# A change to a kernel

A Trainium2 kernel in Tile for eight cores. Each change is traced through the code before it is run; then its result is given, and at the end why.

## The inputs

From the reference program:

~~~python
kernel_name = 'mk_seq_postln_d1_jaxref_r4_49c945'
_drawn_inputs = setup_float32
def setup_float32(seed: int=0):
    np.random.seed(seed)
    _w = jnp.asarray
    def _L0_attn_setup():
        import jax, jax.numpy as jnp
        import numpy as np
        DIM_MODEL = 512
        DQK = 64
        DV = 64
        NUM_HEADS = 32
        NUM_GROUPS = 8
        H_PER_G = NUM_HEADS // NUM_GROUPS
        ROPE_THETA = 10000.0
        RMS_EPS = 1e-06
        def _rope(x):
            d = x.shape[-1]
            s = x.shape[-2]
            inv_freq = 1.0 / ROPE_THETA ** (jnp.arange(0, d, 2, dtype=jnp.float32) / d)
            ang = jnp.arange(s, dtype=jnp.float32)[:, None] * inv_freq[None, :]
            cos, sin = (jnp.cos(ang), jnp.sin(ang))
            x1, x2 = (x[..., :d // 2], x[..., d // 2:])
            return jnp.concatenate([x1 * cos - x2 * sin, x2 * cos + x1 * sin], axis=-1)
        key = jax.random.key(0)
        k1, k2, k3 = jax.random.split(key, 3)
        b, s = (2, 512)
        concat = NUM_HEADS * DQK + NUM_GROUPS * (DQK + DV)
        x = jax.random.normal(k1, (b, s, DIM_MODEL), dtype=jnp.float32)
        w_in = jax.random.normal(k2, (concat, DIM_MODEL), dtype=jnp.float32) * DIM_MODEL ** (-0.5)
        w_out = jax.random.normal(k3, (DIM_MODEL, NUM_HEADS * DV), dtype=jnp.float32) * (NUM_HEADS * DV) ** (-0.5)
        rms_w = jnp.ones((DIM_MODEL,), dtype=jnp.float32)
        return {'x': x, 'w_in': w_in, 'w_out': w_out, 'rms_w': rms_w}
    _L0_attn_in = _L0_attn_setup()
    def _L0_ffn_setup():
        import jax, jax.numpy as jnp
        import numpy as np
        def ternary_quantize(t, threshold, scale):
            return jnp.where(t > threshold, scale, jnp.where(t < -threshold, -scale, 0.0)).astype(t.dtype)
        key = jax.random.key(0)
        k1, k2, k3 = jax.random.split(key, 3)
        B, S, D = (4, 1024, 512)
        x = jax.random.normal(k1, (B, S, D), dtype=jnp.float32)
        weight = jax.random.normal(k2, (D, D), dtype=jnp.float32) * 0.02
        rram_variation = jax.random.normal(k3, (D, D), dtype=jnp.float32) * 0.05
        return {'x': x, 'weight': weight, 'rram_variation': rram_variation}
    _L0_ffn_in = _L0_ffn_setup()
    _d = {'L0_attn_x': _L0_attn_in['x'], 'L0_attn_w_in': _L0_attn_in['w_in'], 'L0_attn_w_out': _L0_attn_in['w_out'], 'L0_attn_rms_w': _L0_attn_in['rms_w'], 'L0_ffn_weight': _L0_ffn_in['weight'], 'L0_ffn_rram_variation': _L0_ffn_in['rram_variation']}
    _x0 = _d['L0_attn_x']
    _d['L0_attn_x'] = jax.random.normal(jax.random.fold_in(jax.random.key(0), 1), (2, 1024, 512), dtype=_x0.dtype)
    del _x0
    return _d
def setup_float32(seed=0):
    import zlib
    import numpy as np
    out = dict(_drawn_inputs(seed))
    spreads = {'L0_attn_rms_w': (1.0, 0.2)}
    factors = {}
    for name, (base, spread) in spreads.items():
        noise = np.random.default_rng([zlib.crc32(name.encode()), seed]).standard_normal(out[name].shape)
        drawn = base * np.exp(spread * noise) if base else spread * noise
        out[name] = jnp.asarray(drawn.astype(out[name].dtype))
    for name, factor in factors.items():
        out[name] = (out[name] * factor).astype(out[name].dtype)
    return out
def setup_inputs():
    return {k: jnp.asarray(v).astype(jnp.bfloat16) for k, v in setup_float32(0).items()}
~~~

## The kernel

This version passes the check below.

~~~python
import numpy as np
import ml_dtypes
from concourse import mybir, bass
from concourse.libnrt import (PhysicalAddress, get_dma_mask_from_physical, logical_to_physical_core_id)
ET = mybir.EngineType
SAFE = 1e18
AF = mybir.ActivationFunctionType
OP = mybir.AluOpType
BF = mybir.dt.bfloat16
F32 = mybir.dt.float32
bf16 = ml_dtypes.bfloat16
def input_shard_spec():
    return {
        "L0_attn_x": ("core_a", None, None),
        "L0_attn_w_out": (None, ("core_b", "hbm")),
    }
def _peer(arm, r):
    lg = arm.logical - arm.logical % 8 + r
    ph = logical_to_physical_core_id(lg, arm.node_id_4, trn_type="TRN2")
    pa = PhysicalAddress.from_phys(ph, node_id=arm.node_id_4)
    return pa, get_dma_mask_from_physical(int(arm) % 128, ph)
def _pick(mask, lo, n):
    e = [k for k in range(16) if mask >> k & 1]
    return sum(1 << k for k in e[lo:lo + n])
def _tables():
    d, s = 64, 1024
    inv = 1.0 / 10000.0 ** (np.arange(0, d, 2, dtype=np.float32) / d)
    ang = np.arange(s, dtype=np.float32)[:, None] * inv[None, :].astype(np.float32)
    cos, sin = np.cos(ang).T, np.sin(ang).T
    c = np.concatenate([cos] * 4, 0)
    sn = np.concatenate([-sin, sin, -sin, sin], 0)
    ident = np.eye(128, dtype=np.float32)
    rot = np.zeros((128, 128), np.float32)
    for m in range(128):
        rot[m ^ 32, m] = 1.0
    half = (np.arange(128)[:, None] // 64 == np.arange(128)[None, :] // 64).astype(np.float32)
    pair = 0.25 * (np.arange(128)[:, None] % 32 == np.arange(128)[None, :] % 32)
    return c.astype(bf16), sn.astype(bf16), np.concatenate([ident, rot, 2 * ident, half], 1).astype(bf16), pair.astype(np.float32)
def kernel(tc, ins, outs):
    nc = tc.nc
    x, w_in, w_out = ins["L0_attn_x"], ins["L0_attn_w_in"], ins["L0_attn_w_out"]
    rms_w, fw, fv = ins["L0_attn_rms_w"], ins["L0_ffn_weight"], ins["L0_ffn_rram_variation"]
    out = outs[0]
    tcos, tsin, tmat, tpair = _tables()
    dcos = nc.inline_tensor(tcos, name="tcos")
    dsin = nc.inline_tensor(tsin, name="tsin")
    dmat = nc.inline_tensor(tmat, name="tmat")
    dpair = nc.inline_tensor(tpair, name="tpair")
    def mm(o, l, r, start, stop):
        nc.tensor.matmul(o, lhsT=l, rhs=r, start=start, stop=stop, skip_group_check=True)
    with (
        tc.tile_pool(name="const", bufs=1) as cp,
        tc.tile_pool(name="work", bufs=2) as wp,
        tc.tile_pool(name="psS", bufs=2, space=bass.MemoryType.PSUM) as psS,
        tc.tile_pool(name="psO", bufs=2, space=bass.MemoryType.PSUM) as psO,
        tc.tile_pool(name="psM", bufs=2, space=bass.MemoryType.PSUM) as psM,
        tc.manual_schedule(engines={ET.PE, ET.Activation, ET.SP, ET.Pool, ET.DVE}),
    ):
        xT = cp.tile([128, 4, 1024], BF, name="xT")
        wraw = cp.tile([128, 4, 768], BF, name="wraw")
        rw = cp.tile([128, 4], BF, name="rw")
        mats = cp.tile([128, 512], BF, name="mats")
        ident, rotm, ident2, half = (mats[:, i * 128:(i + 1) * 128] for i in range(4))
        cosT = cp.tile([128, 1024], BF, name="cosT")
        sinT = cp.tile([128, 1024], BF, name="sinT")
        x0 = cp.tile([128, 2, 512], BF, name="x0")
        nc.scalar.dma_start(out=mats[:], in_=dmat[:, :])
        nc.scalar.dma_start(out=x0[:], in_=x[0, 0:256, :].rearrange("(j p) m -> p j m", p=128))
        sq4 = nc.sync.partition_id() % 4
        nc.sync.dma_start_transpose(out=wraw[:, :, 512:640], in_=w_in[bass.ds(sq4 * 128 + 2048, 128), :])
        nc.sync.dma_start_transpose(out=wraw[:, :, 0:512], in_=w_in[bass.ds(sq4 * 512, 512), :])
        nc.sync.dma_start_transpose(out=wraw[:, :, 640:768], in_=w_in[bass.ds(sq4 * 128 + 2560, 128), :])
        nc.scalar.dma_start(out=rw[:], in_=rms_w[:].rearrange("(k p) -> p k", p=128))
        nc.scalar.dma_start(out=cosT[:, 0:256], in_=dcos[:, 0:256])
        nc.scalar.dma_start(out=sinT[:, 0:256], in_=dsin[:, 0:256])
        nc.scalar.preload_act_table_set("natural_log_exp_and_others")
        for b in range(1, 4):
            nc.sync.dma_start_transpose(out=xT[:, :, b * 256:(b + 1) * 256], in_=x[0, b * 256:(b + 1) * 256, :])
        nc.sync.dma_start(out=cosT[:, 256:1024], in_=dcos[:, 256:1024])
        nc.sync.dma_start(out=sinT[:, 256:1024], in_=dsin[:, 256:1024])
        woT = cp.tile([128, 4, 512], BF, name="woT")
        fT = cp.tile([128, 4, 512], BF, name="fT")
        vT = cp.tile([128, 4, 512], BF, name="vT")
        nc.sync.dma_start_transpose(out=woT[:], in_=w_out[:, :])
        nc.sync.dma_start_transpose(out=fT[:], in_=fw[:, :])
        nc.sync.dma_start_transpose(out=vT[:], in_=fv[:, :])
        pair = cp.tile([128, 128], F32, name="pair")
        xres = [cp.tile([128, 128 if e == 2 else 512], BF, name=f"xres{e}") for e in range(3)]
        def load_res():
            nc.sync.dma_start(out=pair[:], in_=dpair[:, :])
            nc.sync.dma_start(out=xres[0][:], in_=x[0, bass.ds(sq4 * 128, 128), :])
            for t in range(3):
                nc.sync.dma_start(out=xres[1][32 * t:32 * t + 32, :], in_=x[0, bass.ds(sq4 * 32 + 512 + 128 * t, 32), :])
            for o in range(4):
                nc.sync.dma_start(out=xres[2][32 * o:32 * o + 32, :],
                                  in_=x[0, bass.ds(sq4 * 32 + 896, 32), o * 128:(o + 1) * 128])
        eps6 = cp.tile([128, 1], F32, name="eps6")
        nc.vector.memset(eps6[:], 1e-6)
        eps5 = cp.tile([128, 1], F32, name="eps5")
        nc.vector.memset(eps5[:], 1e-5)
        ln33 = cp.tile([128, 1], F32, name="ln33")
        nc.vector.memset(ln33[:], float(np.log(0.33)))
        ones = cp.tile([128, 128], BF, name="ones")
        nc.vector.memset(ones[:], 1.0)
        zeros = cp.tile([128, 512], BF, name="zeros")
        nc.vector.memset(zeros[:], 0.0)
        v1 = cp.tile([128, 8, 2, 65], BF, name="v1")
        nc.vector.memset(v1[:, :, :, 64:65], 1.0)
        rcv = [cp.tile([128, 4, 128 if e == 2 else 512], BF, name=f"rcv{e}") for e in range(3)]
        g = [cp.tile([128, (8, 6, 2)[e], 512], BF, name=f"g{e}") for e in range(3)]
        wT = cp.tile([128, 6, 4, 128], BF, name="wT")
        qk = cp.tile([128, 5, 1024], BF, name="qk")
        ob = cp.tile([128, 8, 512], BF, name="ob")
        oT = cp.tile([128, 4, 1024], BF, name="oT")
        wfT = cp.tile([128, 4, 512], BF, name="wfT")
        rb, cs, s4s, qss, qrs = {}, {}, {}, {}, {}
        def clear(e):
            nc.gpsimd.memset(g[e][:], 0.0)
        def scale_w(f):
            if f in (0, 5):
                o, i = wT[:, f], wraw[:, :, 512 + 128 * (f // 5):640 + 128 * (f // 5)]
                (nc.gpsimd if f == 5 else nc.vector).tensor_tensor(
                    out=o, in0=i, in1=rw[:].unsqueeze(2).to_broadcast([128, 4, 128]), op=OP.mult)
            else:
                (nc.gpsimd if f == 4 else nc.vector).tensor_tensor(out=wT[:, f].rearrange("p k (g d) -> p k g d", g=2),
                                        in0=wraw[:, :, 0:512].rearrange("p k (g h d) -> p h k g d", g=2, h=4)[:, f - 1],
                                        in1=rw[:].unsqueeze(2).unsqueeze(3).to_broadcast([128, 4, 2, 64]), op=OP.mult)
        def prep0(b):
            bs = slice(b * 256, (b + 1) * 256)
            sq = wp.tile([128, 4, 256], BF, name="sq")
            if b == 0:
                pt = psM.tile([128, 4, 256], BF, name="ptx", tag="M")
                for j in range(2):
                    for k in range(4):
                        nc.tensor.transpose(pt[:, k, j * 128:(j + 1) * 128], x0[:, j, k * 128:(k + 1) * 128], ident)
                nc.vector.tensor_copy(out=xT[:, :, bs], in_=pt[:])
                nc.scalar.activation(out=sq[:], in_=pt[:], func=AF.Square)
                s4s[b] = sq
                return
            nc.scalar.activation(out=sq[:], in_=xT[:, :, bs], func=AF.Square)
            s2 = wp.tile([128, 2, 256], BF, name="s2")
            nc.vector.tensor_tensor(out=s2[:], in0=sq[:, 0:2, :], in1=sq[:, 2:4, :], op=OP.add)
            s4 = wp.tile([128, 1, 256], BF, name="s4")
            nc.vector.tensor_tensor(out=s4[:], in0=s2[:, 0:1, :], in1=s2[:, 1:2, :], op=OP.add)
            s4s[b] = s4
        def prep1(b):
            bs = slice(b * 256, (b + 1) * 256)
            s4 = s4s.pop(b)
            nk = s4.shape[1]
            ps = psM.tile([128, 258], F32, name="pss", tag="M")
            for k in range(nk):
                mm(ps[:, 0:256], ones[:], s4[:, k, :], k == 0, k == nk - 1)
            for j in range(2):
                for k in range(nk):
                    mm(ps[:, 256 + j:257 + j], s4[:, k, j * 128:(j + 1) * 128], ones[:, 0:1], k == 0, k == nk - 1)
            lr = wp.tile([128, 258], F32, name="lr")
            nc.scalar.activation(out=lr[:], in_=ps[:], func=AF.Ln, scale=1.0 / 512, bias=eps6[:])
            r = cp.tile([128, 258], F32, name=f"rb{b}")
            nc.scalar.activation(out=r[:], in_=lr[:], func=AF.Exp, scale=-0.5)
            c = cp.tile([128, 2, 256], BF, name=f"cs{b}")
            eng = nc.gpsimd if b else nc.vector
            eng.tensor_tensor(out=c[:, 0, :], in0=cosT[:, bs], in1=r[:, 0:256], op=OP.mult)
            eng.tensor_tensor(out=c[:, 1, :], in0=sinT[:, bs], in1=r[:, 0:256], op=OP.mult)
            rb[b], cs[b] = r, c
        early = {}
        def proj(b, f0, n, part=None):
            bs = slice(b * 256, (b + 1) * 256)
            ps = early.pop(b, None)
            done = int(ps is not None)
            if not done:
                ps = psM.tile([128, 512], F32, name="ps", tag="M")
            for j in range(done, part or n):
                for k in range(4):
                    mm(ps[:, j * 256:(j + 1) * 256], wT[:, f0 + j, k, :], xT[:, k, bs], k == 0, k == 3)
            if part:
                early[b] = ps
                return
            if n == 1:
                for j in range(2):
                    for k in range(4):
                        mm(ps[:, 256 + j * 128:384 + j * 128], xT[:, k, b * 256 + j * 128:b * 256 + (j + 1) * 128],
                           wT[:, 5, k, :], k == 0, k == 3)
            if b not in qss:
                qss[b] = wp.tile([128, 5, 256], BF, name="qs")
            nc.scalar.copy(out=qss[b][:, f0:f0 + n, :], in_=ps[:, 0:n * 256].rearrange("p (j t) -> p j t", j=n))
            if n == 1:
                for j in range(2):
                    nc.vector.tensor_scalar(out=v1[:, 2 * b + j, :, 0:64],
                                            in0=ps[:, 256 + j * 128:384 + j * 128].rearrange("p (g d) -> p g d", g=2),
                                            scalar1=rb[b][:, 256 + j:257 + j], scalar2=None, op0=OP.mult)
        def rotate(b):
            qrs[b] = wp.tile([128, 5, 256], BF, name="qr")
            for i in range(4):
                nc.sync.dma_start(out=qrs[b][32 * i:32 * i + 32], in_=qss[b][32 * (i ^ 1):32 * (i ^ 1) + 32])
        def rope(b, f0, n):
            bs = slice(b * 256, (b + 1) * 256)
            qs = qss[b][:, f0:f0 + n, :]
            if b in qrs:
                pr = qrs[b][:, f0:f0 + n, :]
            else:
                pt = psM.tile([128, 512], F32, name="pr", tag="M")
                mm(pt[:, 0:n * 256], rotm, qs.rearrange("p j t -> p (j t)"), True, True)
                pr = pt[:, 0:n * 256].rearrange("p (j t) -> p j t", j=n)
            c = cs[b]
            cb = c[:, 0, :].unsqueeze(1).to_broadcast([128, n, 256])
            sb = c[:, 1, :].unsqueeze(1).to_broadcast([128, n, 256])
            t1 = wp.tile([128, 5, 256], BF, name="t1")
            nc.vector.tensor_tensor(out=t1[:, 0:n], in0=qs, in1=cb, op=OP.mult)
            t2 = wp.tile([128, 5, 256], BF, name="t2")
            nc.vector.tensor_tensor(out=t2[:, 0:n], in0=pr, in1=sb, op=OP.mult)
            nc.vector.tensor_tensor(out=qk[:, f0:f0 + n, bs], in0=t1[:, 0:n], in1=t2[:, 0:n], op=OP.add)
        fu = {}
        def ffn_weights(i):
            a, step = divmod(i, 5)
            f, o = fT[:, a, :], wfT[:, a, :]
            if step == 0:
                fu[a] = [wp.tile([128, 512], BF, name=n) for n in ("ft", "fu")]
            t, u = fu[a]
            if step == 0:
                nc.vector.tensor_scalar(out=t[:], in0=f, scalar1=0.2, scalar2=None, op0=OP.is_gt)
            elif step == 1:
                nc.vector.tensor_scalar(out=u[:], in0=f, scalar1=-0.2, scalar2=None, op0=OP.is_lt)
            elif step == 2:
                nc.vector.tensor_tensor(out=u[:], in0=u[:], in1=t[:], op=OP.subtract)
            elif step == 3:
                nc.vector.tensor_scalar(out=t[:], in0=vT[:, a, :], scalar1=-1 / 0.6, scalar2=None, op0=OP.mult)
            else:
                nc.vector.tensor_tensor(out=o, in0=u[:], in1=t[:], op=OP.add)
        chunks = ((0, 2), (2, 2), (4, 2), (6, 1), (7, 1))
        its = []
        for c, (b0, nb) in enumerate(chunks):
            for h in range(4):
                if nb == 2:
                    its += [(c, h, (b0, b0 + 1), i == 0, i == c) for i, b0 in enumerate([2 * c] + list(range(0, 2 * c, 2)))]
                else:
                    n0 = b0 - 4
                    its += [(c, h, (b0,) + tuple(range(n0)), True, False), (c, h, tuple(range(n0, b0)), False, True)]
        P, po = {}, {}
        rls = cp.tile([128, 8, 4, 2], F32, name="rls")
        def qk_it(n):
            c, h, kbs, diag, last = its[n]
            b0, nb = chunks[c]
            s = psS.tile([128, 2, 512], F32, name="s", tag="S")
            m = 0
            for j, kb in enumerate(kbs):
                q0 = 128 if kb == b0 + 1 else 0
                w = nb * 128 - q0
                for gg in range(2):
                    sl = slice(64 * gg, 64 * gg + 64)
                    mm(s[:, gg, m:m + w], qk[sl, 0, kb * 128:(kb + 1) * 128],
                       qk[sl, 1 + h, b0 * 128 + q0:(b0 + nb) * 128], True, True)
                m += w
            p = wp.tile([128, 2, 512], BF, name="p", bufs=5)
            nc.scalar.activation(out=p[:, :, 0:m], in_=s[:, :, 0:m], func=AF.Exp, scale=0.125)
            if diag:
                if nb == 2:
                    pd = p[:].rearrange("p g (s q) -> p g s q", s=2)[:, :, :, 0:128]
                    pat = [[0, 2], [0, 2], [1, 128]]
                else:
                    pd, pat = p[:, :, 0:128], [[0, 2], [1, 128]]
                nc.gpsimd.affine_select(out=pd, in_=pd, pattern=pat, base=0,
                                        channel_multiplier=-1, compare_op=OP.is_ge, fill=0.0)
            P[n] = p
        def pv_it(n):
            c, h, kbs, diag, last = its[n]
            b0, nb = chunks[c]
            if diag:
                po[c, h] = psO.tile([128, 2, 2, 65], F32, name="po")
            p = P.pop(n)
            first = diag
            m = 0
            for kb in kbs:
                skip = kb == b0 + 1
                for gg in range(2):
                    for qb in range(skip, nb):
                        col = m + (qb - skip) * 128
                        mm(po[c, h][:, gg, qb, :], p[:, gg, col:col + 128], v1[:, kb, gg, :], first, last)
                        first = False
                m += (nb - skip) * 128
            if last:
                o = po.pop((c, h))
                rl = rls[:, b0:b0 + nb, h, :].rearrange("p q (g o) -> p g q o", o=1)
                nc.vector.reciprocal(out=rl, in_=o[:, :, 0:nb, 64:65])
                nc.vector.tensor_tensor(
                    out=ob[:, b0:b0 + nb, :].rearrange("p q (g h d) -> p g q h d", g=2, h=4)[:, :, :, h, :],
                    in0=o[:, :, 0:nb, 0:64], in1=rl.to_broadcast([128, 2, nb, 64]), op=OP.mult)
        cnt = cp.tile([128, 3], mybir.dt.int32, name="cnt")
        parts = ((0, 4), (4, 7), (7, 8))
        def check(i):
            a, b = parts[i]
            v = rls[:, a:b].rearrange("p t h g -> p (t h g)")
            ok = wp.tile([128, 32], F32, name="ok")[:, 0:8 * (b - a)]
            nc.vector.tensor_scalar(out=ok, in0=v, scalar1=SAFE, scalar2=None, op0=OP.is_le)
            nc.vector.scalar_tensor_tensor(out=ok, in0=v, scalar=1 / SAFE, in1=ok, op0=OP.is_ge, op1=OP.mult)
            safe = wp.tile([128, 1], BF, name="safe")
            nc.vector.tensor_reduce(out=safe[:], in_=ok, axis=mybir.AxisListType.X, op=OP.min)
            go["safe"] = safe
        def vote(i):
            n = (psS if i == 2 else psM).tile([128, 1], F32, name="n", tag="S" if i == 2 else "M")
            mm(n[:], ones[:], go["safe"][:], True, True)
            nc.vector.tensor_copy(out=cnt[:, i:i + 1], in_=n[:])
        def fence(i):
            ta, tb = parts[i]
            rv = nc.values_load(cnt[0:1, i:i + 1], min_val=0, max_val=128)
            with tc.If(rv < 128, preferred_fallthrough_block=False):
                mask = wraw[:].rearrange("p a b -> p (a b)")[:, 0:1920]
                nc.vector.memset(mask, 0.0)
                nc.gpsimd.affine_select(out=mask, in_=mask, pattern=[[-1, 1920]], base=896, channel_multiplier=1,
                                        compare_op=OP.is_ge, fill=-3e38)
                kz = xT[:, 0:2, :]
                nc.vector.memset(kz, 0.0)
                for gg in range(2):
                    sl = slice(64 * gg, 64 * gg + 64)
                    nc.vector.tensor_copy(out=kz[sl, gg, :], in_=qk[sl, 0, :])
                with tc.For_i(ta, tb, 1) as t:
                    with tc.For_i(0, 4, 1) as h:
                        for gg in range(2):
                            s = psS.tile([128, 1024], F32, name="s", tag="S")
                            for k0 in (0, 512):
                                mm(s[:, k0:k0 + 512], qk[:, bass.ds(h + 1, 1), bass.ds(t * 128, 128)], kz[:, gg, k0:k0 + 512], True, True)
                            sc = wp.tile([128, 1024], F32, name="sc", bufs=1)
                            nc.vector.tensor_tensor(out=sc[:], in0=s[:], in1=mask[:, bass.ds(896 - t * 128, 1024)], op=OP.add)
                            mx = wp.tile([128, 1], F32, name="mx")
                            nc.vector.reduce_max(out=mx[:], in_=sc[:], axis=mybir.AxisListType.X)
                            nc.vector.tensor_scalar(out=mx[:], in0=mx[:], scalar1=-0.125, scalar2=None, op0=OP.mult)
                            pr = wp.tile([128, 1024], BF, name="ps_", bufs=1)
                            l = wp.tile([128, 1], F32, name="l")
                            nc.scalar.activation(out=pr[:], in_=sc[:], func=AF.Exp, scale=0.125, bias=mx[:], accum_out=l[:])
                            pt = psM.tile([128, 8, 128], BF, name="ptl", tag="M")
                            for k in range(8):
                                nc.tensor.transpose(pt[:, k, :], pr[:, k * 128:(k + 1) * 128], ident)
                            pT = wp.tile([128, 8, 128], BF, name="pT", bufs=1)
                            nc.vector.tensor_copy(out=pT[:], in_=pt[:])
                            o = psM.tile([128, 64], F32, name="o", tag="M")
                            for k in range(8):
                                mm(o[:], pT[:, k, :], v1[:, k, gg, 0:64], k == 0, k == 7)
                            nc.vector.reciprocal(out=l[:], in_=l[:])
                            nc.vector.tensor_scalar(out=ob[:, bass.ds(t, 1), bass.ds(h * 64 + gg * 256, 64)], in0=o[:].unsqueeze(1),
                                                    scalar1=l[:], scalar2=None, op0=OP.mult)
                for k in range(4):
                    with tc.For_i(ta, tb, 1) as t:
                        pt = psM.tile([128, 128], BF, name="ptt", tag="M")
                        nc.tensor.transpose(pt[:], ob[:, bass.ds(t, 1), k * 128:(k + 1) * 128], ident)
                        nc.vector.tensor_copy(out=oT[:, k, bass.ds(t * 128, 128)], in_=pt[:])
                with tc.For_i(ta, tb, 1) as t:
                    ps = psM.tile([128, 512], F32, name="pw", tag="M")
                    for k in range(4):
                        mm(ps[:], oT[:, k, bass.ds(t * 128, 128)], woT[:, k, :], k == 0, k == 3)
                    nc.vector.tensor_copy(out=snd[i][:, bass.ds(t - ta, 1), :], in_=ps[:].unsqueeze(1))
        def turn(c, hp, pool=psM, tag="M"):
            b0, nb = chunks[c]
            pt = pool.tile([128, 2, 256], BF, name="pt", tag=tag)
            for gg in range(2):
                for qb in range(nb):
                    o = gg * 256 + hp * 128
                    nc.tensor.transpose(pt[:, gg, qb * 128:(qb + 1) * 128], ob[:, b0 + qb, o:o + 128], ident)
            nc.vector.tensor_copy(out=oT[:].rearrange("p (g hp) t -> p hp g t", g=2)[:, hp, :, b0 * 128:(b0 + nb) * 128],
                                  in_=pt[:, :, 0:nb * 128])
        def stats(z, n, split, res):
            st = wp.tile([128, 6], F32, name="st")
            nc.vector.bn_stats(out=st[:n], in_=z)
            mv = wp.tile([128, 2], F32, name="mv")
            nc.vector.bn_aggr(out=mv[:n], in_=st[:n])
            lv = wp.tile([128, 1], F32, name="lv")
            if not split:
                nc.scalar.activation(out=lv[:n], in_=mv[:n, 1:2], func=AF.Ln, bias=eps5[:n])
                res.extend([mv[:n, 0:1], lv])
                return
            nc.vector.scalar_tensor_tensor(out=mv[:, 1:2], in0=mv[:, 0:1], scalar=mv[:, 0:1], in1=mv[:, 1:2],
                                           op0=OP.mult, op1=OP.add)
            pm = psM.tile([128, 2], F32, name="pm", tag="M")
            mm(pm[:], pair[:], mv[:], True, True)
            yield
            m2 = wp.tile([128, 2], F32, name="m2")
            nc.vector.tensor_copy(out=m2[:], in_=pm[:])
            nv = wp.tile([128, 1], F32, name="nv")
            nc.vector.scalar_tensor_tensor(out=nv[:], in0=m2[:, 0:1], scalar=m2[:, 0:1], in1=m2[:, 1:2],
                                           op0=OP.mult, op1=OP.subtract)
            nc.scalar.activation(out=lv[:], in_=nv[:], func=AF.Ln, scale=-1.0, bias=eps5[:])
            res.extend([m2[:, 0:1], lv])
        with tc.tile_pool(name="keep", bufs=1) as kp:
          go = {}
          snd = {}
          for i in range(3):
              go[f"K{i}"], go[f"V{i}"], go[f"F{i}"] = (lambda f=f, i=i: f(i) for f in (check, vote, fence))
          def run(tokens):
            for t in tokens.split():
                f, arg = t[0], t[1:]
                if f == "q":
                    qk_it(int(arg))
                elif f == "p":
                    pv_it(int(arg))
                elif f in "ABC":
                    proj(int(arg), 2 * "ABC".index(f), 2 if f != "C" else 1)
                elif f in "abc":
                    rope(int(arg), 2 * "abc".index(f), 2 if f != "c" else 1)
                elif f == "R":
                    rotate(int(arg))
                elif f == "r":
                    rope(int(arg), 0, 5)
                elif f == "W":
                    pw = psM.tile([128, 512], F32, name="pw", tag="M")
                    for _ in range(int(arg)):
                        mm(pw[:], ones[:], zeros[:], True, True)
                elif f == "Z":
                    clear(int(arg))
                elif f == "H":
                    with tc.high_priority(offset=int(arg.split(":")[0])):
                        run(arg.split(":")[1].replace(",", " "))
                elif f == "k":
                    proj(int(arg), 0, 2, 1)
                elif t == "L":
                    load_res()
                elif f == "w":
                    scale_w(int(arg))
                elif f == "s":
                    prep0(int(arg))
                elif f == "S":
                    prep1(int(arg))
                elif f == "f":
                    ffn_weights(int(arg))
                elif f == "T":
                    turn(int(arg[0]), int(arg[1]))
                else:
                    go[t]()
          run("Z0 W4 s0 w0 W3 k0 w1 w2 w4 w5 Z2 Z1 w3 S0 A0 B0 a0 s1 C0 S1 b0 A1 s2 c0 B1 q0 C1 R1 q1 s3 S2 A2 q2 q3 r1 p0 p1 B2 C2 R2 p2 p3 S3")
          run("q4 q5 A3 q6 q7 p4 p5 B3 q8 q9 r2 p6 p7 C3 R3 L q10 q11 p8 p9 T00 T01 q12 q13 p10 p11 r3")
          with tc.collective(replica_groups=[list(range(8))],
                             shared_outs=[t[:] for t in rcv + g], sems=6) as cc:
            def part0(e, t, ks=(0, 2, 1, 3)):
                t0 = (0, 512, 896)[e] + t * 128
                nh = 2 if e == 2 else 1
                if (e, t) not in go:
                    go[e, t] = [psM.tile([128, 512], F32, name="pw", tag="M") for _ in range(nh)]
                w = 512 // nh
                for k in ks:
                    for i, ps in enumerate(go[e, t]):
                        mm(ps[:, 0:w], oT[:, k, t0:t0 + 128], woT[:, k, i * w:(i + 1) * w], k == 0, k == 3)
            def part1(e, t, eng):
                if e not in snd:
                    snd[e] = kp.tile([128, (4, 3, 1)[e], 512], BF, name=f"snd{e}")
                ps = go.pop((e, t))
                w = 512 // len(ps)
                for i, p_ in enumerate(ps):
                    (nc.scalar.copy if eng[i] == "a" else nc.vector.tensor_copy)(out=snd[e][:, t, i * w:(i + 1) * w], in_=p_[:, 0:w])
            def send(e):
                for arm in tc.SwitchCoreId([ET.Pool]):
                    me = arm.logical % 8
                    tr = []
                    def put(s, d, pa, mask):
                        tr.append(bass.RemoteDMATransfer(
                            srcs=[bass.Src(s)], dsts=[bass.Dst(d, rid=pa.rid, pnc=pa.pnc, write_sem=cc.sems[e].sem)],
                            dma_engine_mask=mask))
                    for i in range(4):
                        pa, m = _peer(arm, me - me % 4 + i)
                        if e == 0:
                            put(snd[e][:, i, :], rcv[e][:, me % 4, :], pa, _pick(m, 4 * i, 4))
                        elif e == 1:
                            for t in range(3):
                                put(snd[e][32 * i:32 * i + 32, t, :], rcv[e][32 * t:32 * t + 32, me % 4, :], pa,
                                    _pick(m, 4 * i + t, 1))
                        else:
                            for o in range(4):
                                put(snd[e][32 * i:32 * i + 32, 0, o * 128:(o + 1) * 128], rcv[e][32 * o:32 * o + 32, me % 4, :],
                                    pa, _pick(m, 4 * i + o, 1))
                    cc.remote_dma_fused(tr)
            def receive(e):
                cc.wait_inc(cc.sems[e], (16, 12, 16)[e], acquire=[rcv[e][:]], expected_ns=3500)
            def tail(e):
                split = e == 2
                n = 96 if e == 1 else 128
                w = 128 if split else 512
                z = psM.tile([128, 512], F32, name="z", tag="M")[0:n, 0:w]
                mm(z, ident2[0:n, 0:n], xres[e][0:n, :], True, False)
                for i in range(4):
                    mm(z, ident[0:n, 0:n], rcv[e][0:n, i, :], False, i == 3)
                if not split:
                    zs = wp.tile([128, 512], F32, name="zs")[0:n, 0:w]
                    nc.scalar.copy(out=zs, in_=z)
                    z = zs
                yield
                res = []
                yield from stats(z, n, split, res)
                mean, lv = res
                sd = wp.tile([128, 1], F32, name="sd")
                rs = wp.tile([128, 1], F32, name="rs")
                nc.scalar.activation(out=sd[:n], in_=lv[:n], func=AF.Exp, scale=0.5, bias=ln33[:n])
                nc.scalar.activation(out=rs[:n], in_=lv[:n], func=AF.Exp, scale=-0.5)
                yield
                lo = wp.tile([128, 1], F32, name="lo")
                nc.vector.tensor_tensor(out=lo[:n], in0=mean, in1=sd[:n], op=OP.subtract)
                a = wp.tile([128, 512], BF, name="a")[0:n, 0:w]
                nc.vector.tensor_scalar(out=a, in0=z, scalar1=mean, scalar2=sd[:n], op0=OP.subtract, op1=OP.is_gt)
                nq = wp.tile([128, 512], BF, name="nq")[0:n, 0:w]
                nc.vector.scalar_tensor_tensor(out=nq, in0=z, scalar=lo[:n], in1=a, op0=OP.is_lt, op1=OP.subtract)
                x1 = wp.tile([128, 512], F32, name="x1")[0:n, 0:w]
                nc.vector.tensor_scalar(out=x1, in0=z, scalar1=mean, scalar2=rs[:n], op0=OP.subtract, op1=OP.mult)
                if not split:
                    yield
                pt = psM.tile([128, 4, 128], BF, name="pt2", tag="M")
                for k in range(w // 128):
                    nc.tensor.transpose(pt[:, k, 0:n], nq[:, k * 128:(k + 1) * 128], ident[0:n, 0:n])
                if split:
                    yield
                nqT = wp.tile([128, 4, 128], BF, name="nqT")
                nc.vector.tensor_copy(out=nqT[:, 0:w // 128, 0:n], in_=pt[:, 0:w // 128, 0:n])
                if not split:
                    yield
                hp = psM.tile([128, 512], F32, name="hp", tag="M")[0:n, 0:w]
                for k in range(4):
                    if split:
                        for o in range(4):
                            mm(hp[32 * o:32 * o + 32], nqT[:, 0, 32 * k:32 * k + 32], wfT[:, k, o * 128:(o + 1) * 128], k == 0, k == 3)
                    else:
                        mm(hp, nqT[:, k, 0:n], wfT[:, k, :], k == 0, k == 3)
                yield
                z2 = wp.tile([128, 512], F32, name="z2")[0:n, 0:w]
                nc.vector.scalar_tensor_tensor(out=z2, in0=hp, scalar=0.3, in1=x1, op0=OP.mult, op1=OP.add)
                res = []
                if not split:
                    yield
                yield from stats(z2, n, split, res)
                mean, lv = res
                rs = wp.tile([128, 1], F32, name="rs2")
                nc.scalar.activation(out=rs[:n], in_=lv[:n], func=AF.Exp, scale=-0.5)
                yield
                o_ = kp.tile([128, w], BF, name=f"o{e}")
                nc.vector.tensor_scalar(out=o_[0:n], in0=z2, scalar1=mean, scalar2=rs[:n], op0=OP.subtract, op1=OP.mult)
                yield
                n_g = (8, 6, 8)[e]
                for arm in tc.SwitchCoreId([ET.Pool]):
                    me = arm.logical % 8
                    pa, m = _peer(arm, 0)
                    q, b = me % 4, me // 4
                    tr = []
                    def put(s, d, lo_, n_):
                        tr.append(bass.RemoteDMATransfer(
                            srcs=[bass.Src(s)], dsts=[bass.Dst(d, rid=pa.rid, pnc=pa.pnc, write_sem=cc.sems[3 + e].sem)],
                            dma_engine_mask=_pick(m, lo_, n_)))
                    if e == 0:
                        for o in range(2):
                            put(o_[:, o * 256:(o + 1) * 256], g[e][:, me, o * 256:(o + 1) * 256], 4 * o, 4)
                    elif e == 1:
                        for t in range(3):
                            put(o_[32 * t:32 * t + 32, :], g[e][32 * q:32 * q + 32, 3 * b + t, :], 2 * t, 2)
                    else:
                        for o in range(4):
                            put(o_[32 * o:32 * o + 32, :], g[e][32 * q:32 * q + 32, b, o * 128:(o + 1) * 128], 2 * o, 2)
                    cc.remote_dma_fused(tr)
                yield
                for arm in tc.SwitchCoreId([ET.Pool]):
                    if arm.logical % 8 == 0:
                        cc.wait_inc(cc.sems[3 + e], 8 * n_g, acquire=[g[e][:]], expected_ns=3500)
                r0, nt = ((0, 4), (512, 3), (896, 1))[e]
                for b in range(2):
                    nc.sync.dma_start(out=out[b, r0:r0 + nt * 128, :].rearrange("(j p) m -> p j m", p=128),
                                      in_=g[e][:, nt * b:nt * b + nt, :])
            for e in range(3):
                it = tail(e)
                go[f"t{e}"] = lambda it=it: next(it, None)
                go[f"X{e}"] = lambda e=e: send(e)
                go[f"Y{e}"] = lambda e=e: receive(e)
                for t in range(4):
                    go[f"m{e}{t}"] = lambda e=e, t=t: part0(e, t)
                    go[f"e{e}{t}av"] = lambda e=e, t=t: part1(e, t, "av")
                    go[f"e{e}{t}a"] = lambda e=e, t=t: part1(e, t, "a")
                    go[f"e{e}{t}v"] = lambda e=e, t=t: part1(e, t, "v")
            go["g2"] = lambda: part0(2, 0, (0, 2))
            go["G2"] = lambda: part0(2, 0, (1, 3))
            go["U4"] = lambda: turn(4, 1, psS, "S")
            run("K0 q14 q15 p12 p13 T10 T11 f0 f1 q16 q17 f2 f3 m00 e00a p14 p15 V0 f4 f5 f6 m01 e01v q18 q19 f7 m02 e02a p16 p17 f8 f9 m03 e03v q20 q21 F0 X0 p18 q22 f10 f11 p19 q23 f12 f13 "
                "f14 f15 p20 p21 q24 q25 f16 f17 p22 p23 q26 q27 f18 f19 T20 T21 p24 p25 Y0 t0 t0 m10 e10a q28 q29 t0 p26 p27 m11 e11a q30 q31 t0 p28 p29 t0 t0 "
                "q32 q33 t0 p30 p31 K1 q34 q35 t0 p32 T30 T31 V1 p33 t0 q36 m12 e12a q37 F1 X1 p34 p35 t0 q38 q39 T40 p36 p37 Y1 p38 t1 t1 p39 g2 K2 U4 V2 G2 e20av F2 X2 "
                "t1 t1 Y2 t2 t2 t1 t2 t2 t1 t2 t1 t2 t1 t1 t2 t2 t2 t1 " + "t2 " * 7)
~~~

## The check

Each version is built for the chip and then run in the instruction-level simulator with its race detector on. The run must end, and the outputs must be finite and agree with the reference within bounds. A version can fail by a data race, a semaphore race, a deadlock, NaN or inf, wrong values, a read of memory that it has not written, or a refusal by the build. The simulator fills memory that was never written with NaN and refuses most reads of bytes that still belong to an earlier tile. Tile gives a tile its slot at its first write; tiles of one tag take their slots in the order in which the code first writes them, while other ready work may be reordered; a deadlock over slots is found when the kernel is built.

## Change 1, to the kernel above

~~~diff
--- before.py
+++ after.py
@@ -493,8 +493,6 @@
                 nc.vector.tensor_scalar(out=a, in0=z, scalar1=mean, scalar2=sd[:n], op0=OP.subtract, op1=OP.is_gt)
                 nq = wp.tile([128, 512], BF, name="nq")[0:n, 0:w]
                 nc.vector.scalar_tensor_tensor(out=nq, in0=z, scalar=lo[:n], in1=a, op0=OP.is_lt, op1=OP.subtract)
-                x1 = wp.tile([128, 512], F32, name="x1")[0:n, 0:w]
-                nc.vector.tensor_scalar(out=x1, in0=z, scalar1=mean, scalar2=rs[:n], op0=OP.subtract, op1=OP.mult)
                 if not split:
                     yield
                 pt = psM.tile([128, 4, 128], BF, name="pt2", tag="M")
@@ -506,6 +504,8 @@
                 nc.vector.tensor_copy(out=nqT[:, 0:w // 128, 0:n], in_=pt[:, 0:w // 128, 0:n])
                 if not split:
                     yield
+                x1 = wp.tile([128, 512], F32, name="x1")[0:n, 0:w]
+                nc.vector.tensor_scalar(out=x1, in0=z, scalar1=mean, scalar2=rs[:n], op0=OP.subtract, op1=OP.mult)
                 hp = psM.tile([128, 512], F32, name="hp", tag="M")[0:n, 0:w]
                 for k in range(4):
                     if split:
@@ -570,5 +570,5 @@
             go["U4"] = lambda: turn(4, 1, psS, "S")
             run("K0 q14 q15 p12 p13 T10 T11 f0 f1 q16 q17 f2 f3 m00 e00a p14 p15 V0 f4 f5 f6 m01 e01v q18 q19 f7 m02 e02a p16 p17 f8 f9 m03 e03v q20 q21 F0 X0 p18 q22 f10 f11 p19 q23 f12 f13 "
                 "f14 f15 p20 p21 q24 q25 f16 f17 p22 p23 q26 q27 f18 f19 T20 T21 p24 p25 Y0 t0 t0 m10 e10a q28 q29 t0 p26 p27 m11 e11a q30 q31 t0 p28 p29 t0 t0 "
-                "q32 q33 t0 p30 p31 K1 q34 q35 t0 p32 T30 T31 V1 p33 t0 q36 m12 e12a q37 F1 X1 p34 p35 t0 q38 q39 T40 p36 p37 Y1 p38 t1 t1 p39 g2 K2 U4 V2 G2 e20av F2 X2 "
-                "t1 t1 Y2 t2 t2 t1 t2 t2 t1 t2 t1 t2 t1 t1 t2 t2 t2 t1 " + "t2 " * 7)
+                "q32 q33 t0 p30 p31 K1 q34 q35 t0 p32 T30 T31 V1 t0 p33 m12 e12v F1 X1 q36 q37 p34 p35 t0 q38 q39 T40 p36 p37 p38 p39 g2 K2 U4 V2 G2 e20av F2 X2 "
+                "Y1 t1 t1 t1 Y2 t2 t2 t1 t1 t2 t2 t1 t2 t1 t2 t1 t1 t2 t2 t2 t1 " + "t2 " * 7)
~~~

### Trace

1. Hunks in order.
 - Hunk one removes `x1` (work pool, tag `x1`) and its DVE `tensor_scalar` reading `z`, `mean`, `rs` from before the `pt2` transposes.
 - Hunk two puts the same two lines after the `nqT` copy and before `hp` (tag `M`).
 - Hunk three reorders tokens: `t0` goes ahead of `p33`, `e12a` becomes `e12v`, `F1 X1` come before `q36 q37`, `Y1` moves after `X2`, and the `t1`/`t2` interleave changes.

2. Does every operand of the moved `x1` still have its writer and bytes? `rs` comes from the second (e=0,1) or third (e=2) segment, and its tag has two slots for one use per tail. `zs` has two slots for two tiles. For e=1, `mean` is `mv[:n, 0:1]`, now alive until segment 5. The `mv` order is t1 first, t2 first, t1 second at t1(7), t2 second at t2(6), so t1's first is free by then. `z2` reads `x1` one segment later. The operands are present.

3. Are the step counts intact? A tail needs ten `next` calls. `t0`: 2+1+1+2, then four more, makes 10. `t1`: 3+2+1+1+2+1 = 10. `t2`: 9 plus 7, and `next(it, None)` absorbs the surplus.

4. Do the middle tokens keep producers first? `T30 T31` still precede `m12`, which reads `oT` at 768. `K1` follows `p31`, the last of tiles 4 to 6. `p35` ends head 1 of chunk 4 before `T40`; `p39` precedes `K2` and `U4`. With `q34..q37` live there are four `p` tiles, then 36 to 39, again four, against `bufs=5`. `e12v` selects the DVE copy and is a registered key. `F1` has only P[34], P[35] outstanding and no open `po`.

5. Could moving `Y1` behind `X2` make cores wait in a ring? `send(2)` reads `snd[2]`, not `rcv[1]`, and every core issues `X1` and `X2` before `Y1`. The counters are separate `cc.sems[e]` with 12 and 16. No cycle arises there. Core 0's `t0`(10) wait needs only sends that precede it on every core.

6. Slots of tag `M` in the tails: `psM` has two. The new end order is t1(1), t1(2), t1(3), Y2, t2(1), t2(2), t1(4), t1(5), t2(3), t2(4), t1(6), t2(5).
 - t1(1): `z` of tail 1 takes slot A, and `nc.scalar.copy(out=zs, in_=z)` frees it.
 - t2(1): `z` of tail 2 takes B. As `split` is true it is not copied out; its last reader is now `x1` in t2(5).
 - t2(2): `pm` takes A. Its reader `nc.vector.tensor_copy(out=m2[:], in_=pm[:])` stands after the `yield`, in t2(3).
 - t1(4): `pt2` of tail 1 needs a slot. A is held by `pm`, B by `z`.

7. Who frees a slot for t1(4)? The earliest release is the `m2` copy on DVE in t2(3). But t1(4) itself contains DVE work: `nc.vector.tensor_copy(out=nqT[:, 0:w // 128, 0:n], ...)`, which reads `pt2`. In code order on DVE that copy comes first, followed by t1(5)'s `x1`, then `m2`. The Trainium skill gives VectorE a strict FIFO queue. So `nqT` waits for the transposes, the transposes wait for a slot, the slot waits for `m2`, and `m2` stands behind `nqT`.

8. Did the former order have the same loop? There the sequence was t1(1..4), Y2, t2(1), t2(2), t1(5), t2(3). The `M` tile taken while `pm` and `z` were live was `hp`, in t1(5), a segment with PE work alone; its DVE reader `z2` came in t1(6), after t2(3). DVE could run `m2` and free A. The new interleave moves t1(4), with its DVE read, into that window.

9. Can reordering open the loop? First writes of `M` stay in code order, so `pt2` of tail 1 precedes `pt2` of tail 2, and `z` in B cannot be released first either: its `x1` sits after tail 2's own `pt2`. Only hoisting `m2` over `nqT` on DVE would help. The kernel runs under `tc.manual_schedule(engines={... ET.DVE})`, whose name suggests written order for DVE, but its body is not printed. That is the remaining uncertainty.

10. Remaining places: if A were freed, t1's `hp` would take A after `nqT`, t2's `pt2` would follow `z2` in t1(6), t2's `hp` would take A after its `nqT` copy, and t2's second `pm` would follow `x1`; these close. The one fault found is the circular wait of step 7, certain if DVE keeps code order and met when slots are assigned at the build. The forecast is a deadlock.

Verdict before the run: it deadlocks (chance of passing: 14 in 100).

### Result

The version deadlocked.

~~~text
concourse.bass_interp.DeadlockException: Deadlock detected!
Tile pt2_4129 (needed by I-4130, InstMatmult from kernel.py::500) is waiting for a slot of tag 'M' of pool 'psM' (bufs=2); all of that tag's slots are held by pm_4127, z_4115.
If the tiles on a line above must be live at the same time, raise bufs= for their tag or give some of them another tag.
Core 0, ins I-4131, InstMatmult from kernel.py::500 deadlocked waiting for instruction I-4130, InstMatmult from kernel.py::500 to start in instruction I-4131
Core 0, ins I-4132, InstMatmult from kernel.py::500 deadlocked waiting for instruction I-4130, InstMatmult from kernel.py::500 to start in instruction I-4132
Core 0, ins I-4135, InstTensorCopy from kernel.py::504 deadlocked waiting for instruction I-4133, InstMatmult from kernel.py::500 to complete in instruction I-4135
Core 0, ins I-4135, InstTensorCopy from kernel.py::504 deadlocked waiting for instruction I-4130, InstMatmult from kernel.py::500 to complete in instruction I-4135
Core 0, ins I-4135, InstTensorCopy from kernel.py::504 deadlocked waiting for instruction I-4131, InstMatmult 
~~~

## Trying a fix

Step 7 found this fault: the waiting `pt2_4129` is tail 1's tile of its fourth `t1`; the holders `pm_4127` and `z_4115` are tail 2's, and I-4135 at line 504 is the `nqT` copy ahead of `m2`. That `t1` returns before `Y2`, as in the passing order.

~~~diff
--- before.py
+++ after.py
@@ -572,3 +572,3 @@
                 "f14 f15 p20 p21 q24 q25 f16 f17 p22 p23 q26 q27 f18 f19 T20 T21 p24 p25 Y0 t0 t0 m10 e10a q28 q29 t0 p26 p27 m11 e11a q30 q31 t0 p28 p29 t0 t0 "
                 "q32 q33 t0 p30 p31 K1 q34 q35 t0 p32 T30 T31 V1 t0 p33 m12 e12v F1 X1 q36 q37 p34 p35 t0 q38 q39 T40 p36 p37 p38 p39 g2 K2 U4 V2 G2 e20av F2 X2 "
-                "Y1 t1 t1 t1 Y2 t2 t2 t1 t1 t2 t2 t1 t2 t1 t2 t1 t1 t2 t2 t2 t1 " + "t2 " * 7)
+                "Y1 t1 t1 t1 t1 Y2 t2 t2 t1 t2 t2 t1 t2 t1 t2 t1 t1 t2 t2 t2 t1 " + "t2 " * 7)
~~~

Tail 1's `pt2` is now freed before tail 2's `z` and `pm` exist. Its `hp` waits for the `m2` copy, with no DVE reader of `hp` ahead of that copy. Tail 2's `pt2` then waits for tail 1's `z2`, which also precedes the `nqT` copy and the moved `x1`. The ten steps of each tail remain. The residual risk is the later `Y1` or a hidden race around the moved `F1`. Chance of passing: 90 in 100.

The patched version passed the check.

The pass confirms that the place of the fourth `t1` was the fault and that the moved `x1` and later `Y1` are harmless; no chip ran the patched version. The patch cures the fault and gives up only that token's new place. The forecast's "before tail 2's `z` and `pm` exist" is too strong: `z` may take the second slot while `pt2` is live, and only `pm` must wait. Running the third `t2` before the fourth `t1` is another place, untested.

## Why change 1 failed

A tile that waits for a slot must not have a reader that stands, on one in-order engine, ahead of the read that frees the slot. The two slots of `M` come from `bufs=2` on `psM`, and the new token string broke the rule. Before the change, the `M` tile first written while tail 2's `z` and `pm` were live was `hp`, whose DVE reader `z2` came after `m2`. Moving `x1` is not the cause.

On a chip. The build stops while the instructions are being ordered, so no program exists and nothing reaches a chip.

The trace in hindsight. Step 7 decided it. Recounted, the token order of step 6, the ten calls of step 3 and the former order of step 8 hold. Step 9 left open whether DVE keeps written order, since the body of `manual_schedule` is not printed; the deadlock fits that it does. Step 9's "Only hoisting" stands, and more firmly, because tail 2's `x1` also needs `mean` and `rs` from `m2`. Step 10 names no second fault, and the patched version, which keeps the moved `x1` and the later `Y1`, showed none.

To carry over. When interleaved generators share a tag and their steps are reordered, list the live tiles at each first write, and check that the read which frees the first slot does not come later on the same engine than a read of the tile waiting for that slot.
